# A change to a kernel

A Trainium2 kernel in Tile for eight cores. Each change is traced through the code before it is run; then its result is given, and at the end why.

## The inputs

From the reference program:

~~~python
kernel_name = 'mk_recurrent_d1_jaxref_r4_85f685'
_drawn_inputs = setup_float32
def setup_float32(seed: int=0):
    np.random.seed(seed)
    _w = jnp.asarray
    def _L0_attn_setup():
        import jax, jax.numpy as jnp
        import numpy as np
        B, S, D, H = (2, 512, 512, 16)
        HD = D // H
        NEG = jnp.float32(-1000000000.0)
        key = jax.random.key(0)
        ks = jax.random.split(key, 6)
        slopes = np.array([2 ** (-8.0 * (i + 1) / H) for i in range(H)], dtype=np.float32)
        return {'hidden_states': jax.random.normal(ks[0], (B, S, D), jnp.float32), 'qkv_w': jax.random.normal(ks[1], (3 * D, D), jnp.float32) * (1.0 / np.sqrt(D)), 'qkv_b': jax.random.normal(ks[2], (3 * D,), jnp.float32) * 0.01, 'out_w': jax.random.normal(ks[3], (D, D), jnp.float32) * (1.0 / np.sqrt(D)), 'out_b': jax.random.normal(ks[4], (D,), jnp.float32) * 0.01, 'alibi_slopes': jnp.asarray(slopes)}
    _L0_attn_in = _L0_attn_setup()
    def _L0_ffn_setup():
        import jax, jax.numpy as jnp
        import numpy as np
        B, S, H, E, K, I = (2, 256, 512, 32, 8, 192)
        key = jax.random.key(0)
        ks = jax.random.split(key, 5)
        scaled = lambda k, shp, fan: jax.random.normal(k, shp, jnp.float32) * fan ** (-0.5)
        return {'hidden_states': jax.random.normal(ks[0], (B, S, H), jnp.float32), 'router_w': scaled(ks[1], (E, H), H), 'w_gate': scaled(ks[2], (E, H, I), H), 'w_up': scaled(ks[3], (E, H, I), H), 'w_down': scaled(ks[4], (E, I, H), I)}
    _L0_ffn_in = _L0_ffn_setup()
    _d = {'L0_attn_hidden_states': _L0_attn_in['hidden_states'], 'L0_attn_qkv_w': _L0_attn_in['qkv_w'], 'L0_attn_qkv_b': _L0_attn_in['qkv_b'], 'L0_attn_out_w': _L0_attn_in['out_w'], 'L0_attn_out_b': _L0_attn_in['out_b'], 'L0_attn_alibi_slopes': _L0_attn_in['alibi_slopes'], 'L0_ffn_router_w': _L0_ffn_in['router_w'], 'L0_ffn_w_gate': _L0_ffn_in['w_gate'], 'L0_ffn_w_up': _L0_ffn_in['w_up'], 'L0_ffn_w_down': _L0_ffn_in['w_down']}
    _x0 = _d['L0_attn_hidden_states']
    _d['L0_attn_hidden_states'] = jax.random.normal(jax.random.fold_in(jax.random.key(0), 1), (2, 1024, 512), dtype=_x0.dtype)
    del _x0
    return _d
def setup_float32(seed=0):
    import zlib
    import numpy as np
    out = dict(_drawn_inputs(seed))
    spreads = {}
    factors = {'L0_attn_qkv_b': 40.9, 'L0_attn_out_b': 44.5}
    for name, (base, spread) in spreads.items():
        noise = np.random.default_rng([zlib.crc32(name.encode()), seed]).standard_normal(out[name].shape)
        drawn = base * np.exp(spread * noise) if base else spread * noise
        out[name] = jnp.asarray(drawn.astype(out[name].dtype))
    for name, factor in factors.items():
        out[name] = (out[name] * factor).astype(out[name].dtype)
    return out
def setup_inputs():
    return {k: jnp.asarray(v).astype(jnp.bfloat16) for k, v in setup_float32(0).items()}
~~~

## The kernel

This version passes the check below. Parts that the changes do not touch are left out, as marked.

~~~python
from contextlib import ExitStack
import ml_dtypes
import numpy as np
import concourse.bass as bass
import concourse.tile as tile
from concourse import mybir
from concourse.kernels.custom_comms.operand import DstId, remote_transfer
from concourse.libnrt import (
    TRN2_NUM_CORES_PER_NODE,
    PhysicalAddress,
    get_dma_mask_from_physical,
    logical_to_physical_core_id,
)
BF = mybir.dt.bfloat16
# ... lines 15 to 18 left out
GROUPS = [list(range(8))]
EPS = 1e-5
SCALE = float(1.0 / np.sqrt(32.0))
CAP = 56
SHIFT = 50.0
# ... lines 24 to 33 left out
ENG = 8
def gather0(tc, cc, recv, dst, src):
    for arm in tc.SwitchCoreId([mybir.EngineType.Pool], n=4 * TRN2_NUM_CORES_PER_NODE):
# ... lines 37 to 40 left out
        eng = [i for i in range(16) if mask >> i & 1][:ENG]
        cc.remote_dma_fused(
            [
                remote_transfer(
                    dst_ids=[DstId(rid=pa.rid, pnc=pa.pnc)],
                    dma_engine_mask=sum(1 << i for i in eng),
                    remote_sem=recv.sem,
                    src=src,
                    dst=dst[:, rank, :],
                )
            ]
        )
        if rank == 0:
            cc.wait_inc(recv, 8 * len(eng), acquire=[dst])
def kernel(tc, ins, outs):
    nc = tc.nc
    x = ins["L0_attn_hidden_states"]
    qkvw = ins["L0_attn_qkv_w"]
    qkvb = ins["L0_attn_qkv_b"]
    outw = ins["L0_attn_out_w"]
    outb = ins["L0_attn_out_b"]
    slopes = ins["L0_attn_alibi_slopes"]
    rtw = ins["L0_ffn_router_w"]
    wgd = ins["L0_ffn_w_gate"]
    wud = ins["L0_ffn_w_up"]
    wdd = ins["L0_ffn_w_down"]
    out = outs[0]
    pid = nc.partition_id()
    bat = pid // 4
    grp = pid % 4
    ident_t = nc.inline_tensor(_bf(np.eye(128)), name="ident_t")
    tri_t = nc.inline_tensor(_bf(np.triu(np.ones((128, 128)), 1)), name="tri_t")
    with ExitStack() as st:
        st.enter_context(nc.allow_non_contiguous_dma(reason="layouts"))
        const = st.enter_context(tc.tile_pool(name="const", bufs=1))
        work = st.enter_context(tc.tile_pool(name="work", bufs=2))
        ps = st.enter_context(tc.tile_pool(name="ps", bufs=2, space=bass.MemoryType.PSUM))
        midst = ExitStack()
        mid = midst.enter_context(tc.tile_pool(name="mid", bufs=1))
        attst = ExitStack()
        att = attst.enter_context(tc.tile_pool(name="att", bufs=1))
        def T(shape, dt, name):
            return const.tile(shape, dt, name=name)
        def M(shape, dt, name):
            return mid.tile(shape, dt, name=name)
        def A(shape, dt, name):
            return att.tile(shape, dt, name=name)
        def P(name, tag, dt=F32, shape=(128, 512)):
            return ps.tile(list(shape), dt, name=name, tag=tag)
        xr = M([128, 8, 512], BF, "xr")
        xb = x[bass.ds(bat, 1), :, :].rearrange("o (t p) d -> p (o t) d", p=128)
        for i in range(4):
            nc.sync.dma_start(out=xr[:, 2 * i : 2 * i + 2, :], in_=xb[:, 2 * i : 2 * i + 2, :])
        slb = T([128, 4], BF, "slb")
        nc.scalar.dma_start(out=slb[:], in_=slopes[:].rearrange("(o n) -> o n", o=1).to_broadcast([128, 4]))
        ident = T([128, 128], BF, "ident")
        nc.scalar.dma_start(out=ident[:], in_=ident_t[:, :])
        rwr = A([32, 512], BF, "rwr")
        nc.scalar.dma_start(out=rwr[:], in_=rtw[:, :])
        tri = T([128, 128], BF, "tri")
        nc.scalar.dma_start(out=tri[:], in_=tri_t[:, :])
        wraw = A([128, 3, 512], BF, "wraw")
        nc.sync.dma_start(
            out=wraw[:],
            in_=qkvw[:, :].rearrange("(j g r) d -> r g j d", j=3, g=4)[:, bass.ds(grp, 1), :, :].rearrange("r o j d -> r (o j) d"),
        )
        qkb = T([128, 3], BF, "qkb")
        nc.sync.dma_start(
            out=qkb[:],
            in_=qkvb[:].rearrange("(j g r) -> r g j", j=3, g=4)[:, bass.ds(grp, 1), :].rearrange("r o j -> r (o j)"),
        )
        wgu = M([128, 2, 8, 4, 192], BF, "wgu")
        wdA = M([128, 8, 512], BF, "wdA")
        wdB = M([128, 4, 512], BF, "wdB")
        for hf in range(2):
            es = slice(hf * 4, hf * 4 + 4)
            for j, src in ((0, wgd), (1, wud)):
                nc.sync.dma_start(
                    out=wgu[:, j, es, :, :].rearrange("p e c i -> p e (c i)"),
                    in_=src[es, :, :].rearrange("e (p c) i -> p e (c i)", c=4),
                )
            if hf == 0:
                nc.sync.dma_start(out=wdA[:], in_=wdd[:, 0:128, :].rearrange("e p n -> p e n"))
                for k in range(2):
                    nc.sync.dma_start(
                        out=wdB[64 * k : 64 * k + 64, :, :],
                        in_=wdd[:, 128:192, :].rearrange("(m k) p n -> k p m n", k=2)[k],
                    )
        owr = A([128, 4, 512], BF, "owr")
        nc.sync.dma_start(out=owr[:], in_=outw[:, :].rearrange("(n p) d -> p n d", p=128))
        obb = T([128, 512], BF, "obb")
# ... lines 132 to 219 stand in the diff
        sel = A([128, 8, 32], BF, "sel")
        selo = A([128, 8, 8], BF, "selo")
        pm = M([128, 8, 8], F32, "pm")
        pmb = A([128, 8, 8], BF, "pmb")
# ... lines 224 to 232 stand in the diff
                    nc.tensor.matmul(lg[:, tt, :], xnT[:, c, t * 128 : (t + 1) * 128], rwT[:, c, :], start=(c == 0), stop=(c == 3))
            nc.vector.tensor_copy(L[:, s4, :], lg[:])
# ... lines 235 to 279 stand in the diff
                io64[:].unsqueeze(1).to_broadcast([128, 8, 64]),
# ... lines 281 to 290 stand in the diff
                for e in range(8):
# ... lines 292 to 317 stand in the diff
            if p:
                th = work.tile([128, NS], BF, name="th")
                nc.scalar.activation(th[o, :], src[s_, :], AF.Tanh, scale=0.5)
                nc.vector.scalar_tensor_tensor(dst[o, :], th[o, :], 1.0, src[s_, :], op0=ALU.add, op1=ALU.mult)
            else:
                nc.scalar.activation(dst[o, :], src[s_, :], AF.Silu)
            return dst
        def gu(e, part, p, tag):
            ep, k = e // 2, e % 2
            pt = P("p" + part, tag, F32, (128, NS))
            for c in range(4):
# ... lines 329 to 337 stand in the diff
                    hold.pop(e)[:].rearrange("p (t s) -> p t s", t=8),
                    half,
                    pt[:].rearrange("p (t s) -> p t s", t=8),
                    op0=ALU.mult,
# ... lines 342 to 348 stand in the diff
                    half,
                    pt[64:128, :].rearrange("p (t s) -> p t s", t=8),
# ... lines 351 to 375 stand in the diff
                nc.tensor.matmul(
                    pss[:, i, 0:n],
                    kT[32 * h : 32 * h + 32, kb * 128 : kb * 128 + 128],
                    qT[32 * h : 32 * h + 32, q0 : q0 + n],
# ... lines 380 to 395 stand in the diff
            oac = oacs[qh]
            for i in range(2):
                h = hp * 2 + i
                for qb in range(off // 128, 4):
                    a = qb * 128 - off
                    nc.tensor.matmul(
                        oac[qb // 2][:, qb % 2, h, :],
                        pT[:, i, a : a + 128],
                        V[:, kb, h, :],
# ... lines 405 to 448 stand in the diff
        def down(ep, th):
            pds = [P("pd", "s", F32, (128, 2, 512)) for _ in range(2)]
            for i in range(2):
                tp = 2 * th + i
                for k in range(2):
                    e = 2 * ep + k
                    nc.tensor.matmul(
                        pds[i][:, k, :], hA[:, e, 2 * tp : 2 * tp + 2, :].rearrange("p t s -> p (t s)"), wdA[:, e, :], start=True, stop=False
                    )
            for i in range(2):
                tp = 2 * th + i
                for k in range(2):
                    ks = slice(64 * k, 64 * k + 64)
# ... lines 462 to 478 stand in the diff
            cs = slice(hf * 256, hf * 256 + 256)
            for tp in range(4):
                pc = P("pc", "s", F32, (128, 2, 512))
                for e in range(8):
                    for i in range(2):
                        ks = slice(64 * i, 64 * i + 64)
                        nc.tensor.matmul(pc[:, i, 0:256], SelT[ks, tp, e, :], y[ks, e, tp, cs], start=(e == 0), stop=(e == 7))
                if tp % 2:
                    nc.vector.tensor_copy(partv[:, hf, 2 * tp : 2 * tp + 2, :], pc[:, :, 0:256])
                else:
                    nc.scalar.copy(partv[:, hf, 2 * tp : 2 * tp + 2, :], pc[:, :, 0:256])
            with tc.collective(replica_groups=GROUPS, shared_outs=[pR[:, hf, :, :]], sems=1) as cc:
                (rs_,) = cc.sems
                inc = cc.remote_dma_broadcast_einops(
                    pR[:, hf, :, :], partv[:, hf, :, :], remote_sem=rs_, rearrange="R p S f -> S p R f"
                )
                cc.wait_inc(rs_, inc, acquire=[pR[:, hf, :, :]])
        sS = T([128, 2, 512], BF, "sS")
        for b in range(2):
            po = P("po", "o")
            for g in range(4):
                nc.tensor.matmul(po[:], oR[:, b * 4 + g, :], owT[:, g, :], start=(g == 0), stop=(g == 3))
            nc.vector.tensor_tensor(sS[:, b, :], po[:], obb[:], op=ALU.add)
        al = xg[:].rearrange("p c e t s -> p (c e t s)")[:, 0:8192].rearrange("p (h r f) -> p h r f", h=2, r=8)
        fin = T([128, 2, 512], BF, "fin")
        with tc.collective(replica_groups=GROUPS, shared_outs=[al], sems=2) as cc:
            for hf in range(2):
                cs = slice(hf * 256, hf * 256 + 256)
                pf = P("pf", "m", F32, (128, 2, 256))
                for b in range(2):
                    for g in range(4):
                        nc.tensor.matmul(pf[:, b, :], ident[:], pR[:, hf, b * 4 + g, :], start=(g == 0), stop=(g == 3))
                a = work.tile([128, 2, 256], BF, name="a")
                nc.scalar.activation(a[:], pf[:], AF.Silu)
                a2 = work.tile([128, 2, 256], BF, name="a2")
                nc.vector.tensor_tensor(a2[:], a[:], sS[:, :, cs], op=ALU.mult)
                fv = fin[:, hf, :].rearrange("p (b f) -> p b f", b=2)
                nc.vector.tensor_tensor(fv, a2[:], xres[:, :, cs], op=ALU.add)
                gather0(tc, cc, cc.sems[hf], al[:, hf], fin[:, hf, :])
                for b in range(2):
                    nc.sync.dma_start(
                        out=out[b, :, cs].rearrange("(t p) d -> p t d", p=128),
                        in_=al[:, hf][:, :, b * 256 : b * 256 + 256],
                    )
        midst.close()
~~~

## The check

Each version is built for the chip and then run in the instruction-level simulator with its race detector on. The run must end, and the outputs must be finite and agree with the reference within bounds. A version can fail by a data race, a semaphore race, a deadlock, NaN or inf, wrong values, a read of memory that it has not written, or a refusal by the build. The simulator fills memory that was never written with NaN and refuses most reads of bytes that still belong to an earlier tile. Tile gives a tile its slot at its first write; tiles of one tag take their slots in the order in which the code first writes them, while other ready work may be reordered; a deadlock over slots is found when the kernel is built.

## Change 1, to the kernel above

~~~diff
--- before.py
+++ after.py
@@ -132,88 +132,25 @@
         nc.sync.dma_start(out=obb[:], in_=outb[:].rearrange("(o n) -> o n", o=1).to_broadcast([128, 512]))
         xres = T([128, 2, 512], BF, "xres")
         nc.sync.dma_start(out=xres[:], in_=x[:, bass.ds(pid * 128, 128), :].rearrange("b p d -> p b d"))
-        mhalf = T([128, 2], F32, "mhalf")
-        nc.vector.memset(mhalf[:], -0.5)
+        mhalf = T([128, 8], F32, "mhalf")
         shf = T([128, 1], F32, "shf")
-        nc.vector.memset(shf[:], SHIFT)
         io64 = T([128, 64], BF, "io64")
-        nc.gpsimd.iota(io64[:], pattern=[[1, 64]], base=0, channel_multiplier=0, allow_small_or_imprecise_dtypes=True)
         rel = A([128, 1024], F32, "rel")
-        nc.gpsimd.iota(rel[:], pattern=[[-1, 1024]], base=0, channel_multiplier=1, allow_small_or_imprecise_dtypes=True)
-        nc.gpsimd.tensor_scalar(rel[:, 0:128], rel[:, 0:128], 0.0, None, op0=ALU.min)
         hA = M([128, 8, 8, 64], BF, "hA")
         hB = M([128, 4, 8, 64], BF, "hB")
         V = A([128, 8, 4, 33], BF, "V")
         slf = T([128, 4], F32, "slf")
-        nc.gpsimd.tensor_copy(slf[:], slb[:])
+        qbf = T([128, 3], F32, "qbf")
+        qbs = T([128, 1], F32, "qbs")
         D = A([128, 4, 1024], BF, "D")
-        for h in range(4):
-            nc.scalar.activation(D[:, h, :], rel[:], AF.Exp, scale=slf[:, h : h + 1])
-        nc.gpsimd.affine_select(
-            D[:, :, 0:128], D[:, :, 0:128], pattern=[[0, 4], [1, 128]], compare_op=ALU.is_ge, fill=0.0, base=0, channel_multiplier=-1
-        )
         xnA = xr
         xnT = M([128, 4, 1024], BF, "xnT")
+        wT = T([128, 4, 3, 128], BF, "wT")
+        rwT = T([128, 4, 32], BF, "rwT")
         mv = A([128, 8, 2], F32, "mv")
         ac = A([128, 4, 2], F32, "ac")
         rs = A([128, 8], F32, "rs")
         junk = A([128, 512], BF, "junk")
-        def stats_dve(t):
-            stt = work.tile([128, 6], F32, name="stt")
-            nc.vector.bn_stats(stt[:], xr[:, t, :])
-            nc.vector.bn_aggr(mv[:, t, :], stt[:])
-        def stats_act(t):
-            i = t - 4
-            nc.scalar.activation(junk[:], xr[:, t, :], AF.Copy, accum_out=ac[:, i, 0:1])
-            nc.scalar.activation(junk[:], xr[:, t, :], AF.Square, accum_out=ac[:, i, 1:2])
-            nc.vector.tensor_scalar(mv[:, t, 0:1], ac[:, i, 0:1], 1.0 / 512, None, op0=ALU.mult)
-            m2 = work.tile([128, 1], F32, name="m2")
-            nc.vector.tensor_tensor(m2[:], mv[:, t, 0:1], mv[:, t, 0:1], op=ALU.mult)
-            nc.vector.scalar_tensor_tensor(mv[:, t, 1:2], ac[:, i, 1:2], 1.0 / 512, m2[:], op0=ALU.mult, op1=ALU.subtract)
-        def norm(ts):
-            n = len(ts)
-            s_ = slice(ts[0], ts[0] + n)
-            ve = work.tile([128, 2], F32, name="ve")
-            nc.vector.tensor_scalar(ve[:, 0:n], mv[:, s_, 1], EPS, None, op0=ALU.add)
-            nc.gpsimd.tensor_tensor(rs[:, s_], ve[:, 0:n], mhalf[:, 0:n], op=ALU.pow)
-            for t in ts:
-                nc.vector.tensor_scalar(xnA[:, t, :], xr[:, t, :], mv[:, t, 0:1], rs[:, t : t + 1], op0=ALU.subtract, op1=ALU.mult)
-                pt = P("ptx", "mo"[t % 2], BF)
-                for c in range(4):
-                    nc.tensor.transpose(pt[:, c * 128 : (c + 1) * 128], xnA[:, t, :].rearrange("p (n c) -> p c n", c=4)[:, c, :], ident[:])
-                (nc.vector.tensor_copy if t % 2 else nc.scalar.copy)(
-                    xnT[:, :, t * 128 : (t + 1) * 128], pt[:].rearrange("p (c n) -> p c n", c=4)
-                )
-        for t in range(2):
-            stats_dve(t)
-        norm([0, 1])
-        for t in range(2, 4):
-            stats_dve(t)
-        norm([2, 3])
-        stats_act(5)
-        stats_act(7)
-        stats_dve(4)
-        norm([4, 5])
-        stats_dve(6)
-        norm([6, 7])
-        rwT = T([128, 4, 32], BF, "rwT")
-        pt = P("ptr", "s", BF, (128, 128))
-        for c in range(4):
-            nc.tensor.transpose(pt[:, c * 32 : (c + 1) * 32], rwr[:].rearrange("p (n c) -> p c n", c=4)[:, c, :], ident[0:32, 0:32])
-        nc.scalar.copy(rwT[:], pt[:].rearrange("p (c n) -> p c n", c=4))
-        wT = T([128, 4, 3, 128], BF, "wT")
-        for j in range(3):
-            pt = P("ptw", "s", BF)
-            for c in range(4):
-                nc.tensor.transpose(pt[:, c * 128 : (c + 1) * 128], wraw[:, j, :].rearrange("p (n c) -> p c n", c=4)[:, c, :], ident[:])
-            nc.scalar.copy(wT[:, :, j, :], pt[:].rearrange("p (c n) -> p c n", c=4))
-        qbf = T([128, 3], F32, "qbf")
-        nc.gpsimd.tensor_copy(qbf[:], qkb[:])
-        qbs = T([128, 1], F32, "qbs")
-        nc.gpsimd.tensor_scalar(qbs[:], qkb[:, 0:1], SCALE, None, op0=ALU.mult)
-        nc.gpsimd.memset(V[:, :, :, 32:33], 1.0)
-        nc.gpsimd.memset(hA[:, :, :, CAP:64], 0.0)
-        nc.gpsimd.memset(hB[:, :, :, CAP:64], 0.0)
         L = A([128, 8, 32], F32, "L")
         t8 = A([128, 8, 8], F32, "t8")
         Lr = A([128, 8, 32], F32, "Lr")
@@ -224,9 +161,53 @@
         Le = A([128, 8, 32], F32, "Le")
         sm = A([128, 8], F32, "sm")
         Wo = A([128, 8, 8], BF, "Wo")
-        def router(hf):
+        qT = A([128, 1024], BF, "qT")
+        kT = A([128, 1024], BF, "kT")
+        Sel = M([128, 8, 8, 64], BF, "Sel")
+        Selw = M([128, 8, 8, 64], BF, "Selw")
+        xg = M([128, 4, 8, 8, CAP], BF, "xg")
+        wx = M([128, 8, 4, 128], BF, "wx")
+        owT = T([128, 4, 512], BF, "owT")
+        oT = T([128, 8, 128], BF, "oT")
+        rl = T([128, 8, 4], F32, "rl")
+        SelT = xnT[:].rearrange("p a (b c) -> p a b c", b=8)
+        def stats_dve(t):
+            stt = work.tile([128, 6], F32, name="stt")
+            nc.vector.bn_stats(stt[:], xr[:, t, :])
+            nc.vector.bn_aggr(mv[:, t, :], stt[:])
+        def stats_act(t):
+            i = t - 4
+            nc.scalar.activation(junk[:], xr[:, t, :], AF.Copy, accum_out=ac[:, i, 0:1])
+            nc.scalar.activation(junk[:], xr[:, t, :], AF.Square, accum_out=ac[:, i, 1:2])
+        def stats_fix(t0, n):
+            s_ = slice(t0, t0 + n)
+            i_ = slice(t0 - 4, t0 - 4 + n)
+            nc.vector.tensor_scalar(mv[:, s_, 0], ac[:, i_, 0], 1.0 / 512, None, op0=ALU.mult)
+            m2 = work.tile([128, 4], F32, name="m2")
+            nc.vector.tensor_tensor(m2[:, 0:n], mv[:, s_, 0], mv[:, s_, 0], op=ALU.mult)
+            nc.vector.scalar_tensor_tensor(mv[:, s_, 1], ac[:, i_, 1], 1.0 / 512, m2[:, 0:n], op0=ALU.mult, op1=ALU.subtract)
+        def rstd(t0, n):
+            s_ = slice(t0, t0 + n)
+            ve = work.tile([128, 4], F32, name="ve")
+            nc.vector.tensor_scalar(ve[:, 0:n], mv[:, s_, 1], EPS, None, op0=ALU.add)
+            nc.gpsimd.tensor_tensor(rs[:, s_], ve[:, 0:n], mhalf[:, 0:n], op=ALU.pow)
+        def apply(t):
+            nc.vector.tensor_scalar(xnA[:, t, :], xr[:, t, :], mv[:, t, 0:1], rs[:, t : t + 1], op0=ALU.subtract, op1=ALU.mult)
+        def xpose(t, eng):
+            pt = P("ptx", "mo"[t % 2], BF)
+            for c in range(4):
+                nc.tensor.transpose(pt[:, c * 128 : (c + 1) * 128], xnA[:, t, :].rearrange("p (n c) -> p c n", c=4)[:, c, :], ident[:])
+            eng(xnT[:, :, t * 128 : (t + 1) * 128], pt[:].rearrange("p (c n) -> p c n", c=4))
+        def wpose(j, eng):
+            pt = P("ptw", "s", BF)
+            for c in range(4):
+                nc.tensor.transpose(pt[:, c * 128 : (c + 1) * 128], wraw[:, j, :].rearrange("p (n c) -> p c n", c=4)[:, c, :], ident[:])
+            eng(wT[:, :, j, :], pt[:].rearrange("p (c n) -> p c n", c=4))
+        def dtab(h):
+            nc.scalar.activation(D[:, h, :], rel[:], AF.Exp, scale=slf[:, h : h + 1])
+        def logits(hf):
             s4 = slice(hf * 4, hf * 4 + 4)
-            lg = P("lg", "m", F32, (128, 4, 32))
+            lg = P("lg", "s", F32, (128, 4, 32))
             for tt in range(4):
                 t = hf * 4 + tt
                 for c in range(4):
@@ -235,45 +216,29 @@
             for tt in range(4):
                 t = hf * 4 + tt
                 nc.vector.max(t8[:, t, :], L[:, t, :])
+            for tt in range(4):
+                t = hf * 4 + tt
                 nc.vector.match_replace(Lr[:, t, :], t8[:, t, :], L[:, t, :], -3e38)
             nc.vector.tensor_tensor(sel[:, s4, :], L[:, s4, :], Lr[:, s4, :], op=ALU.not_equal)
             nc.vector.tensor_copy(selo[:, s4, :], sel[:, s4, bass.ds(grp * 8, 8)])
+            nc.gpsimd.tensor_tensor(Le[:, s4, :], L[:, s4, :], t8[:, s4, 0:1].to_broadcast([128, 4, 32]), op=ALU.subtract)
+        def slots(hf):
+            s4 = slice(hf * 4, hf * 4 + 4)
             pp = P("pp", "o", F32, (128, 4, 8))
             nc.tensor.matmul(pp[:], tri[:], selo[:, s4, :], start=True, stop=True)
             nc.vector.scalar_tensor_tensor(pm[:, s4, :], pp[:], 1.0, selo[:, s4, :], op0=ALU.add, op1=ALU.mult)
             nc.vector.tensor_scalar(pmb[:, s4, :], pm[:, s4, :], -1.0, None, op0=ALU.add)
-            nc.gpsimd.tensor_tensor(Le[:, s4, :], L[:, s4, :], t8[:, s4, 0:1].to_broadcast([128, 4, 32]), op=ALU.subtract)
+        def wexp(hf):
+            s4 = slice(hf * 4, hf * 4 + 4)
             nc.scalar.activation(Le[:, s4, :], Le[:, s4, :], AF.Exp)
             nc.gpsimd.tensor_tensor(Le[:, s4, :], Le[:, s4, :], sel[:, s4, :], op=ALU.mult)
+        def wnorm(hf):
+            s4 = slice(hf * 4, hf * 4 + 4)
             nc.vector.tensor_reduce(sm[:, s4], Le[:, s4, :], axis=AX.X, op=ALU.add)
             nc.vector.reciprocal(sm[:, s4], sm[:, s4])
             nc.gpsimd.tensor_tensor(
                 Wo[:, s4, :], Le[:, s4, bass.ds(grp * 8, 8)], sm[:, s4].unsqueeze(2).to_broadcast([128, 4, 8]), op=ALU.mult
             )
-        qT = A([128, 1024], BF, "qT")
-        kT = A([128, 1024], BF, "kT")
-        def proj(hf):
-            cs = slice(hf * 512, hf * 512 + 512)
-            for j, dst in ((0, qT), (1, kT)):
-                pq = P("pq", "mo"[j])
-                for c in range(4):
-                    nc.tensor.matmul(pq[:], wT[:, c, j, :], xnT[:, c, cs], start=(c == 0), stop=(c == 3))
-                nc.scalar.activation(
-                    dst[:, cs], pq[:], AF.Identity, bias=(qbs[:] if j == 0 else qbf[:, 1:2]), scale=(SCALE if j == 0 else 1.0)
-                )
-            pv = P("pv", "mo"[hf], F32, (128, 4, 128))
-            for tt in range(4):
-                t = hf * 4 + tt
-                for c in range(4):
-                    nc.tensor.matmul(pv[:, tt, :], xnT[:, c, t * 128 : (t + 1) * 128], wT[:, c, 2, :], start=(c == 0), stop=(c == 3))
-            nc.scalar.copy(V[:, hf * 4 : hf * 4 + 4, :, 0:32], pv[:].rearrange("p t (h d) -> p t h d", h=4))
-        router(0)
-        proj(0)
-        router(1)
-        proj(1)
-        Sel = M([128, 8, 8, 64], BF, "Sel")
-        Selw = M([128, 8, 8, 64], BF, "Selw")
-        xg = M([128, 4, 8, 8, CAP], BF, "xg")
         def mksel(t):
             nc.vector.tensor_tensor(
                 Sel[:, t, :, :],
@@ -281,10 +246,24 @@
                 pmb[:, t, :].unsqueeze(2).to_broadcast([128, 8, 64]),
                 op=ALU.is_equal,
             )
+        def mkselw(t):
             nc.gpsimd.tensor_tensor(Selw[:, t, :, :], Sel[:, t, :, :], Wo[:, t, :].unsqueeze(2).to_broadcast([128, 8, 64]), op=ALU.mult)
+        def qk(j, hf):
+            cs = slice(hf * 512, hf * 512 + 512)
+            pq = P("pq", "mo"[j])
+            for c in range(4):
+                nc.tensor.matmul(pq[:], wT[:, c, j, :], xnT[:, c, cs], start=(c == 0), stop=(c == 3))
+            nc.scalar.activation(
+                (qT, kT)[j][:, cs], pq[:], AF.Identity, bias=(qbs[:] if j == 0 else qbf[:, 1:2]), scale=(SCALE if j == 0 else 1.0)
+            )
+        def vproj(hf, eng):
+            pv = P("pv", "mo"[hf], F32, (128, 4, 128))
+            for tt in range(4):
+                t = hf * 4 + tt
+                for c in range(4):
+                    nc.tensor.matmul(pv[:, tt, :], xnT[:, c, t * 128 : (t + 1) * 128], wT[:, c, 2, :], start=(c == 0), stop=(c == 3))
+            eng(V[:, hf * 4 : hf * 4 + 4, :, 0:32], pv[:].rearrange("p t (h d) -> p t h d", h=4))
         def dispatch(t, c2):
-            if c2 == 0:
-                mksel(t)
             pg = P("pgt", "m", BF, (128, 2, 8, CAP))
             for ci in range(2):
                 c = c2 * 2 + ci
@@ -292,26 +271,24 @@
                     nc.tensor.transpose(
                         pg[:, ci, e, :], xnA[:, t, :].rearrange("p (n c) -> p c n", c=4)[:, c, :], Sel[:, t, e, 0:CAP]
                     )
+            yield
             (nc.scalar.copy if c2 else nc.vector.tensor_copy)(xg[:, 2 * c2 : 2 * c2 + 2, :, t, :], pg[:])
-        SelT = xnT[:].rearrange("p a (b c) -> p a b c", b=8)
-        def selt(tp):
-            pt = P("pst", "m", BF, (128, 8, 128))
+        def selt(tp, tag):
+            pt = P("pst", tag, BF, (128, 8, 128))
             for e in range(8):
                 for i in range(2):
                     nc.tensor.transpose(pt[64 * i : 64 * i + 64, e, :], Selw[:, 2 * tp + i, e, :], ident[:])
-            if tp % 2:
-                nc.vector.tensor_copy(SelT[:, tp, :, :], pt[:])
-            else:
-                nc.scalar.copy(SelT[:, tp, :, :], pt[:])
-        owT = T([128, 4, 512], BF, "owT")
-        def mkow(n):
-            pt = P("pto", "m", BF)
+            yield
+            (nc.vector.tensor_copy if tp % 2 else nc.scalar.copy)(SelT[:, tp, :, :], pt[:])
+        def mkow(n, tag, eng):
+            pt = P("pto", tag, BF)
             for c in range(4):
                 nc.tensor.transpose(pt[:, c * 128 : (c + 1) * 128], owr[:, n, c * 128 : (c + 1) * 128], ident[:])
-            nc.vector.tensor_copy(owT[:, :, n * 128 : (n + 1) * 128], pt[:].rearrange("p (c n) -> p c n", c=4))
+            yield
+            eng(owT[:, :, n * 128 : (n + 1) * 128], pt[:].rearrange("p (c n) -> p c n", c=4))
         NS = 8 * CAP
         hold = {}
-        def gate(src, e, part, p, name):
+        def gate(src, part, p, name):
             dst = work.tile([128, NS], BF, name=name, bufs=3)
             o = slice(0, 128) if part == "g" else slice(64, 128)
             s_ = slice(0, 128) if part == "g" else slice(0, 64)
@@ -329,9 +306,10 @@
                 xe = xg[:, c, e, :, :].rearrange("p t s -> p (t s)")
                 w = {"g": wgu[:, 0, e, c, 0:128], "u": wgu[:, 1, e, c, 0:128], "x": wx[:, e, c, :]}[part]
                 nc.tensor.matmul(pt[:], w, xe, start=(c == 0), stop=(c == 3))
+            yield
             half = 0.5 if p else 1.0
             if part == "g":
-                hold[e] = gate(pt, e, "g", p, "sg")
+                hold[e] = gate(pt, "g", p, "sg")
             elif part == "u":
                 nc.vector.scalar_tensor_tensor(
                     hA[:, e, :, 0:CAP],
@@ -342,7 +320,7 @@
                     op1=ALU.mult,
                 )
             else:
-                sx = gate(pt, e, "x", p, "sx")
+                sx = gate(pt, "x", p, "sx")
                 nc.vector.scalar_tensor_tensor(
                     hB[64 * k : 64 * k + 64, ep, :, 0:CAP],
                     sx[64:128, :].rearrange("p (t s) -> p t s", t=8),
@@ -351,25 +329,14 @@
                     op0=ALU.mult,
                     op1=ALU.mult,
                 )
-        NE_T = 5
-        fills = [[(dispatch, (t, c2)) for c2 in range(2)] for t in range(8)]
-        fills += [[(gu, (e, p, True, "m"))] for e in range(NE_T) for p in "gux"]
-        rest = [(gu, (e, p, False)) for e in range(NE_T, 8) for p in "gux"]
-        oT = T([128, 8, 128], BF, "oT")
-        rl = T([128, 8, 4], F32, "rl")
-        wx = M([128, 8, 4, 128], BF, "wx")
-        for hf in range(2):
-            es = slice(hf * 4, hf * 4 + 4)
-            for j in range(2):
-                nc.gpsimd.tensor_copy(wx[:, es, :, 64 * j : 64 * j + 64], wgu[:, j, es, :, 128:192])
         oacs = {}
         pts = {}
+        def geom(qh, kb):
+            off = max(0, kb * 128 - qh * 512)
+            return off, 512 - off
         def scores(qh, kb, hp):
-            off = max(0, kb * 128 - qh * 512)
-            n = 512 - off
+            off, n = geom(qh, kb)
             q0 = qh * 512 + off
-            pT = att.tile([128, 2, 512], BF, name="pT", bufs=6)
-            pts[qh, kb, hp] = pT
             pss = P("pss", "s", F32, (128, 2, 512))
             for i in range(2):
                 h = hp * 2 + i
@@ -380,16 +347,19 @@
                     start=True,
                     stop=True,
                 )
+            return pss
+        def expo(s, pss):
+            n = geom(s[0], s[1])[1]
+            pT = att.tile([128, 2, 512], BF, name="pT", bufs=6)
+            pts[s] = pT
             nc.scalar.activation(pT[:, :, 0:n], pss[:, :, 0:n], AF.Exp, bias=shf[:])
         def weigh(qh, kb, hp):
-            off = max(0, kb * 128 - qh * 512)
-            n = 512 - off
+            off, n = geom(qh, kb)
             j0 = qh * 512 + off - kb * 128
             pT = pts[qh, kb, hp]
-            hs2 = slice(hp * 2, hp * 2 + 2)
-            nc.vector.tensor_tensor(pT[:, :, 0:n], pT[:, :, 0:n], D[:, hs2, j0 : j0 + n], op=ALU.mult)
+            nc.vector.tensor_tensor(pT[:, :, 0:n], pT[:, :, 0:n], D[:, hp * 2 : hp * 2 + 2, j0 : j0 + n], op=ALU.mult)
         def pv_(qh, kb, hp):
-            off = max(0, kb * 128 - qh * 512)
+            off, n = geom(qh, kb)
             pT = pts.pop((qh, kb, hp))
             if kb == 0 and hp == 0:
                 oacs[qh] = [P("oac", "o", F32, (128, 2, 4, 33)) for _ in range(2)]
@@ -405,44 +375,154 @@
                         start=(kb == 0 and h == 0 and qb % 2 == 0),
                         stop=(h == 3 and qb % 2 == 1 and kb == qh * 4 + qb),
                     )
-        def finish(qh):
-            oac = oacs[qh]
+        ons = {}
+        def onorm(qh):
+            oac = oacs.pop(qh)
             for i in range(2):
                 qs = slice(qh * 4 + 2 * i, qh * 4 + 2 * i + 2)
                 nc.vector.reciprocal(rl[:, qs, :], oac[i][:, :, :, 32])
-                on = work.tile([128, 2, 4, 32], BF, name="on")
+                on = work.tile([128, 2, 4, 32], BF, name="on", bufs=4)
+                ons[qh, i] = on
                 nc.vector.tensor_tensor(
                     on[:], oac[i][:, :, :, 0:32], rl[:, qs, :].unsqueeze(3).to_broadcast([128, 2, 4, 32]), op=ALU.mult
                 )
-                po = P("pot", "m", BF, (128, 2, 128))
-                for k in range(2):
-                    nc.tensor.transpose(po[:, k, :], on[:, k, :, :].rearrange("p h d -> p (h d)"), ident[:])
-                nc.scalar.activation(oT[:, qs, :], po[:], AF.Identity, bias=qbf[:, 2:3])
+        def ounit(qh, i, tag):
+            qs = slice(qh * 4 + 2 * i, qh * 4 + 2 * i + 2)
+            po = P("pot", tag, BF, (128, 2, 128))
+            for k in range(2):
+                nc.tensor.transpose(po[:, k, :], ons[qh, i][:, k, :, :].rearrange("p h d -> p (h d)"), ident[:])
+            yield
+            nc.scalar.activation(oT[:, qs, :], po[:], AF.Identity, bias=qbf[:, 2:3])
+        def fin_gen(g):
+            for _ in g:
+                pass
+        V_, S_ = nc.vector.tensor_copy, nc.scalar.copy
+        ENGS = {mybir.EngineType.PE, mybir.EngineType.Activation, mybir.EngineType.DVE}
+        with tc.manual_schedule(engines=ENGS | {mybir.EngineType.Pool}):
+            nc.vector.memset(mhalf[:], -0.5)
+            nc.vector.memset(shf[:], SHIFT)
+            nc.gpsimd.iota(rel[:], pattern=[[-1, 1024]], base=0, channel_multiplier=1, allow_small_or_imprecise_dtypes=True)
+            nc.vector.tensor_copy(slf[:], slb[:])
+            nc.vector.tensor_scalar(rel[:, 0:128], rel[:, 0:128], 0.0, None, op0=ALU.min)
+            pt = P("ptr", "s", BF, (128, 128))
+            for c in range(4):
+                nc.tensor.transpose(pt[:, c * 32 : (c + 1) * 32], rwr[:].rearrange("p (n c) -> p c n", c=4)[:, c, :], ident[0:32, 0:32])
+            nc.scalar.copy(rwT[:], pt[:].rearrange("p (c n) -> p c n", c=4))
+            dtab(0)
+            dtab(1)
+            stats_dve(0)
+            stats_dve(1)
+            rstd(0, 2)
+            stats_dve(2)
+            stats_dve(3)
+            rstd(2, 2)
+            stats_act(5)
+            stats_act(6)
+            apply(0)
+            apply(1)
+            xpose(0, S_)
+            xpose(1, S_)
+            stats_dve(4)
+            stats_fix(5, 2)
+            rstd(4, 3)
+            apply(2)
+            apply(3)
+            stats_act(7)
+            xpose(2, V_)
+            xpose(3, S_)
+            apply(4)
+            apply(5)
+            apply(6)
+            stats_fix(7, 1)
+            rstd(7, 1)
+            xpose(4, V_)
+            xpose(5, S_)
+            apply(7)
+            for j in range(2):
+                wpose(j, S_)
+            xpose(6, V_)
+            xpose(7, S_)
+            wpose(2, V_)
+            nc.gpsimd.tensor_copy(qbf[:], qkb[:])
+            nc.gpsimd.tensor_scalar(qbs[:], qkb[:, 0:1], SCALE, None, op0=ALU.mult)
+            nc.gpsimd.iota(io64[:], pattern=[[1, 64]], base=0, channel_multiplier=0, allow_small_or_imprecise_dtypes=True)
+            nc.gpsimd.affine_select(
+                D[:, 0:2, 0:128], D[:, 0:2, 0:128], pattern=[[0, 2], [1, 128]], compare_op=ALU.is_ge, fill=0.0, base=0, channel_multiplier=-1
+            )
+            nc.gpsimd.memset(V[:, :, :, 32:33], 1.0)
+            logits(0)
+            logits(1)
+            qk(0, 0)
+            slots(0)
+            qk(1, 0)
+            wexp(0)
+            slots(1)
+            mksel(0)
+            dtab(2)
+            wnorm(0)
+            mksel(1)
+            vproj(0, S_)
+            wexp(1)
+            dtab(3)
+            nc.gpsimd.affine_select(
+                D[:, 2:4, 0:128], D[:, 2:4, 0:128], pattern=[[0, 2], [1, 128]], compare_op=ALU.is_ge, fill=0.0, base=0, channel_multiplier=-1
+            )
+            wnorm(1)
+            mkselw(0)
+            mkselw(1)
+            nc.gpsimd.memset(hA[:, :, :, CAP:64], 0.0)
+            nc.gpsimd.memset(hB[:, :, :, CAP:64], 0.0)
+        NE_T = 5
         steps = [(qh, kb, hp) for qh in range(2) for kb in range(4 * (qh + 1)) for hp in range(2)]
+        fills = [[], []] + [[dispatch(t, c2) for c2 in range(2)] for t in range(8)]
+        fills += [[gu(e, p, True, "m")] for e in range(NE_T) for p in "gux"]
         LAG = 2
-        for i, s in enumerate(steps + [None] * LAG):
-            if s is not None:
-                scores(*s)
-                weigh(*s)
-            if i >= LAG:
-                d = steps[i - LAG]
-                pv_(*d)
-                if d == (0, 3, 1):
-                    finish(0)
-            if fills:
-                for f, a in fills.pop(0):
-                    f(*a)
-        finish(1)
-        assert not fills
-        for n in range(4):
-            mkow(n)
-        for tp in range(4):
-            selt(tp)
-        oR = T([128, 8, 128], BF, "oR")
-        with tc.collective(replica_groups=GROUPS, shared_outs=[oR[:]], sems=1) as cc:
-            (rs_,) = cc.sems
-            inc = cc.remote_dma_broadcast_einops(oR[:], oT[:], remote_sem=rs_, rearrange="R p S f -> S p R f")
-            cc.wait_inc(rs_, inc, acquire=[oR[:]])
+        wxs = [(j, hf) for hf in range(2) for j in range(2)]
+        with tc.manual_schedule(engines=ENGS):
+            pend = []
+            extra = {0: [lambda: qk(0, 1), lambda: qk(1, 1)], 1: [lambda: vproj(1, S_)]}
+            for i in range(len(steps) + LAG):
+                s = steps[i] if i < len(steps) else None
+                pss = scores(*s) if s else None
+                if i < 6:
+                    mksel(i + 2)
+                    mkselw(i + 2)
+                if i >= LAG:
+                    d = steps[i - LAG]
+                    pv_(*d)
+                cur = fills.pop(0) if fills else []
+                if i == 10:
+                    for g in pend:
+                        fin_gen(g)
+                    pend = []
+                for g in cur:
+                    next(g)
+                if i >= LAG:
+                    if d == (0, 3, 1):
+                        onorm(0)
+                if s and i >= 1:
+                    weigh(*steps[i - 1])
+                elif 0 <= i - 1 < len(steps):
+                    weigh(*steps[i - 1])
+                for g in pend:
+                    fin_gen(g)
+                if s:
+                    expo(s, pss)
+                for f in extra.get(i, []):
+                    f()
+                if wxs and i >= 4:
+                    j, hf = wxs.pop(0)
+                    es = slice(hf * 4, hf * 4 + 4)
+                    nc.gpsimd.tensor_copy(wx[:, es, :, 64 * j : 64 * j + 64], wgu[:, j, es, :, 128:192])
+                pend = cur
+            for g in pend:
+                fin_gen(g)
+            rest = list(fills)
+            for u in rest:
+                for g in u:
+                    next(g)
+                    fin_gen(g)
+            onorm(1)
         attst.close()
         ypool = midst.enter_context(tc.tile_pool(name="ypool", bufs=1))
         y = ypool.tile([128, 8, 4, 512], BF, name="y")
@@ -462,17 +542,29 @@
                     nc.tensor.matmul(
                         pds[i][:, k, :], hB[ks, ep, 2 * tp : 2 * tp + 2, :].rearrange("p t s -> p (t s)"), wdB[ks, ep, :], start=False, stop=True
                     )
+            yield
             nc.vector.tensor_copy(y[:, 2 * ep : 2 * ep + 2, 2 * th, :], pds[0][:])
             nc.scalar.copy(y[:, 2 * ep : 2 * ep + 2, 2 * th + 1, :], pds[1][:])
-        downs = [(ep, th) for ep in range(4) for th in range(2)]
-        for i, (f, a) in enumerate(rest):
-            f(*a, "mo"[i % 2])
-            if i % 3 == 1:
-                down(*downs.pop(0))
-            if i % 3 == 2 and len(downs) > 4:
-                down(*downs.pop(0))
-        while downs:
-            down(*downs.pop(0))
+        with tc.manual_schedule(engines=ENGS):
+            G = lambda e, p, t: gu(e, p, False, t)
+            units = [
+                G(5, "g", "m"), ounit(0, 0, "o"), ounit(0, 1, "o"), G(5, "u", "m"), ounit(1, 0, "o"), ounit(1, 1, "o"),
+                G(5, "x", "m"), mkow(0, "o", V_), mkow(1, "o", S_), down(0, 0), G(6, "g", "m"), mkow(2, "o", V_), mkow(3, "o", S_), down(0, 1),
+                G(6, "u", "m"), down(1, 0), G(6, "x", "o"), down(1, 1), G(7, "g", "m"), down(2, 0), G(7, "u", "o"), down(2, 1),
+                G(7, "x", "m"), selt(0, "o"), selt(1, "o"), down(3, 0), selt(2, "m"), selt(3, "o"), down(3, 1),
+            ]
+            pend = None
+            for u in units:
+                next(u)
+                if pend:
+                    fin_gen(pend)
+                pend = u
+            fin_gen(pend)
+        oR = T([128, 8, 128], BF, "oR")
+        with tc.collective(replica_groups=GROUPS, shared_outs=[oR[:]], sems=1) as cc:
+            (rs_,) = cc.sems
+            inc = cc.remote_dma_broadcast_einops(oR[:], oT[:], remote_sem=rs_, rearrange="R p S f -> S p R f")
+            cc.wait_inc(rs_, inc, acquire=[oR[:]])
         partv = xr[:].rearrange("p t d -> p (t d)").rearrange("p (h s f) -> p h s f", h=2, s=8)
         pR = T([128, 2, 8, 256], BF, "pR")
         for hf in range(2):
~~~

### Trace

1. Hunks in order.
 - 132 on: `mhalf` grows to [128, 8]. Tiles are declared early, and the statistics, transposes and `D` build become helpers.
 - 161 on: `router` splits into `logits` (`lg` moves from tag "m" to "s"), `slots`, `wexp` and `wnorm`. `mkselw` leaves `mksel`.
 - 246 to 331: `proj` becomes `qk` and `vproj`. `dispatch`, `selt`, `mkow` and `gu` become generators, with matmuls before `yield` and evacuation after.
 - 329 to 405: `scores`, `expo` and `weigh` are separated.
 - 405 on: `finish` becomes `onorm` and `ounit`. Two `manual_schedule` blocks hold the front and the attention loop.
 - 462 on: a third `manual_schedule` block after `attst.close()` runs `units`, now including `ounit`, `mkow` and `selt`. The `oR` collective moves after it.

2. PSUM. "s" holds [128, 2, 512] F32 = 4096 bytes = 2 banks, times 2 slots = 4 banks. "m" and "o" are at most 2048 bytes each, times 2 slots = 4 banks. The total is 8, the count the Trainium skill gives on its PSUM page. `lg` at 512 bytes fits in "s".

3. SBUF growth: `mhalf` +24 bytes, `on` two more buffers at 512 bytes, and some [128, 4] scratch. This is small.

4. Front statistics. `stats_act` runs for 5, 6 and 7, filling `ac` rows 1, 2 and 3. `stats_fix(5, 2)` reads rows 1:3 and writes `mv` 5:7; `stats_dve(4)` writes row 4; `rstd(4, 3)` reads 4:7. `stats_fix(7, 1)` reads row 3. Every row has a writer, and `mhalf` is set before the first `pow`.

5. Can fixed queue order in the front block form a cycle?
 - "s" goes `ptr`, `ptw` 0, 1, 2, `lg` 0, 1. `ptw` 2 needs the ACT copy of `ptw` 0, already queued.
 - DVE reaches `mksel(0)` needing `io64`. The Pool iota precedes the `Le` subtracts, so it is not behind anything DVE does later.
 - `wnorm(0)` needs the Pool multiply after `wexp(0)`. ACT reaches `wexp(0)` after `qk(0, 0)` and `qk(1, 0)`, which need only PE.
 - `slots(0)` uses "o" after `ptx` 7, and `qk(1, 0)` takes the other "o" slot.
 No cycle appears.

6. `D` columns: the first `affine_select` covers heads 0:2 after `dtab(0)` and `dtab(1)`, the second 2:4 after `dtab(3)`. `weigh` reads follow both in code order. The clamp of `rel[:, 0:128]` moved to DVE and precedes `dtab(0)`.

7. Attention loop, 24 steps and LAG 2, so i runs 0 to 25.
 - i = 0: `scores`, `expo`, then `qk(0, 1)` on "m" and `qk(1, 1)` on "o".
 - i = 1: `scores`, `weigh(0)`, `expo`, `vproj(1)` on "o".
 - i = 2: `scores` needs the "s" slot freed by `expo` of step 0. `pv_(0)` takes both "o" slots after the ACT reads of `pq` and `pv`, both queued at i = 0 and 1.
 - i = 9: `pv_` of (0, 3, 1), then `onorm(0)`. At i = 10 the new `oac` pair takes "o" after those DVE reads.
 - i = 24: `weigh(23)`; i = 25: `pv_(23)`. All steps are covered.

8. Does `dispatch` hang on "m"? At i = 3 two new `pgt` tiles want slots while the two of i = 2 are unread. Their copies are later in the text, but on DVE behind `weigh(2)` and on ACT ahead of `expo(3)`. Neither needs the blocked transposes: `weigh(2)` needs `expo` of i = 2, and `scores(3)` is already ahead on PE. The slots free. At i = 10 the pending copies are issued first.

9. `fills` has 2 empty + 8 dispatch + 15 `gu` = 25 entries, all popped by i = 24, so `rest` is empty. `mksel(t)` for t = 2 to 7 runs at i = t - 2, before `dispatch(t)` at i = t + 2. `wx` is written at i = 4 to 7, and the first "x" unit is at i = 12.

10. Third block. The "o" order `ounit` x4, `mkow` 0, 1, 2, 3, `selt` keeps at most two open. `down(3, 0)` follows `G(7, "x")`, so `hA` and `hB` are complete. `SelT` overwrites `xnT` after the last `vproj` read. `ons` keeps four buffers, and `oT` is complete before the moved collective.

11. Which pools own the operands of the units that moved past `attst.close()`? `Selw`, `hA`, `hB` and `xg` are from `mid`; `ident`, `oT` and `owT` from `const`; `ons` from `work`. But `mkow` reads `owr[:, n, c * 128 : (c + 1) * 128]`, and the untouched line is `owr = A([128, 4, 512], BF, "owr")`, with `A` calling `att.tile`. Before the change `mkow` ran ahead of `attst.close()`; now all four calls run after it.

12. Who takes those bytes? `ypool` opens right after the close and `y` is 8 * 4 * 512 * 2 = 32768 bytes per partition. If `att` starts the freed region, `rwr` takes 1024 bytes, `wraw` 3072, and `owr` lies at 4096 to 8192, inside `y[:, 1]`. `down(0, 0)` finishes by writing `y[:, 0:2, 0]` and `y[:, 0:2, 1]`, after `next` of `G(6, "g")` but before `mkow(2)` and `mkow(3)` are issued in text order.

13. Could dependencies hold `y` back? If the releases of `att` count accessors traced after the close, the first `y` write waits for the `mkow(3)` transposes. PE can reach those: the "o" copies of `mkow(0)` and `mkow(1)` precede the `y` write on DVE and ACT. That would be correct, with no deadlock. If the close ends `owr`'s ownership, `mkow` reads bytes not belonging to `owr`. The printed kernel does not settle which; the read through a closed pool is plain.

14. Weighing. Steps 4 to 10 close the schedule, slot and index suspicions. The one remaining fault is the `owr` read after its pool is closed and its region offered to `y`. It would be a read of bytes no longer `owr`'s. A release that waits for late readers would let it pass, so the forecast carries real doubt.

Verdict before the run: it reads memory that it has not written, or goes out of bounds (chance of passing: 40 in 100).

### Result

The version passed the check.

## Why change 1 passed

A near version deadlocked:

~~~text
concourse.bass_interp.DeadlockException: Deadlock detected!
Tile pq_584 (needed by I-585, InstMatmult from kernel.py::255) is waiting for a slot of tag 'o' of pool 'ps' (bufs=2); all of that tag's slots are held by oac_535, oac_536.
If the tiles on a line above must be live at the same time, raise bufs= for their tag or give some of them another tag.
Core 0, ins I-586, InstMatmult from kernel.py::255 deadlocked waiting for instruction I-585, InstMatmult from kernel.py::255 to start in instruction I-586
Core 0, ins I-587, InstMatmult from kernel.py::255 deadlocked waiting for instruction I-586, InstMatmult from kernel.py::255 to start in instruction I-587
[cut]
~~~

From that version to this one:

~~~diff
--- before.py
+++ after.py
@@ -475,5 +475,5 @@
         NE_T = 5
         steps = [(qh, kb, hp) for qh in range(2) for kb in range(4 * (qh + 1)) for hp in range(2)]
-        fills = [[dispatch(t, c2) for c2 in range(2)] for t in range(8)]
+        fills = [[], []] + [[dispatch(t, c2) for c2 in range(2)] for t in range(8)]
         fills += [[gu(e, p, True, "m")] for e in range(NE_T) for p in "gux"]
         LAG = 2
@@ -481,5 +481,5 @@
         with tc.manual_schedule(engines=ENGS):
             pend = []
-            extra = {1: [lambda: qk(0, 1)], 2: [lambda: qk(1, 1)], 3: [lambda: vproj(1, S_)]}
+            extra = {0: [lambda: qk(0, 1), lambda: qk(1, 1)], 1: [lambda: vproj(1, S_)]}
             for i in range(len(steps) + LAG):
                 s = steps[i] if i < len(steps) else None
@@ -492,4 +492,8 @@
                     pv_(*d)
                 cur = fills.pop(0) if fills else []
+                if i == 10:
+                    for g in pend:
+                        fin_gen(g)
+                    pend = []
                 for g in cur:
                     next(g)
~~~

The place that decides is tag "o" of pool `ps`, which has two slots. In the attention loop `pv_` takes both at kb == 0, hp == 0 with `[P("oac", "o", F32, (128, 2, 4, 33)) for _ in range(2)]`, and they stay held until `onorm(0)` reads them at i = 9. Any other "o" tile first written between i = 2 and i = 9 must wait for that read. PE is in `ENGS`, so it follows code order, and the `pv_` matmuls that `onorm(0)` needs stand behind the waiting matmul.

The passing line is `extra = {0: [lambda: qk(0, 1), lambda: qk(1, 1)], 1: [lambda: vproj(1, S_)]}`. Both "o" users, `pq` from `"mo"[1]` and `pv` from `"mo"[1]`, are issued before `pv_` first runs at i = LAG = 2, and their ACT reads are queued by then. The near version put `qk(1, 1)` at i = 2, after `pv_` in the same trip. The message names exactly this: `pq_584` waits, and `oac_535, oac_536` hold all of tag 'o'. Its `vproj(1, S_)` at i = 3 would have met the same full tag (not run).

The rule, from the code and the message: on a fixed queue, a tile whose slot is freed only by work behind it never starts.

On a chip. No chip run of this version is shown, and a pass in the simulator leaves that open.

The trace in hindsight. Step 14 went wrong, and the verdict with it. Step 11 quoted `owr = A([128, 4, 512], BF, "owr")` and found, correctly, that `mkow` reads it after `attst.close()`. Step 14 then ranked a read of bytes no longer `owr`'s first, assuming that the close could end ownership of `owr` while reads were still to be issued. A tile's release depends on all its accessors and the schedule is made when the context exits, so a first write of `y` over the bytes of `owr` has to wait for the `mkow(3)` transposes. Step 13 had already worked out that this wait makes no cycle. The pass agrees: the late read is in the passing version and was not refused.

Step 7 had the deciding place right: "o" is used at i = 0 and 1, then `pv_` at i = 2.

Step 10 lists the "o" order incompletely. `G(6, "x", "o")` and `G(7, "u", "o")` stand between `mkow(3)` and `selt(0)`, and `selt(2)` uses "m". At most two are still open, so its conclusion stands.

Step 5 says that `qk(0, 0)` and `qk(1, 0)` need only PE. Their activations also read `qbs` and `qbf`, which Pool writes earlier in the block, and the matmuls of `qk(1, 0)` stand on PE behind the `slots(0)` matmul, which reads `selo` from DVE. None of this closes a cycle, so that conclusion stands too.

To carry over. When a hand-ordered loop mixes short-lived tiles with an accumulator pair that fills a tag, check that each other user of that tag is issued and its reader queued before the pair's first write, or is first written only after the pair's last read is issued. A read traced after a pool's close is not by itself a fault in this framework; test whether the wait it imposes on the next owner can be met.
